# A change to a kernel

A Trainium2 kernel in Tile. Each change is traced through the code before it is run; then its result is given, and at the end why.

## The inputs

From the reference program:

~~~python
kernel_name = 'mk_prb_d1_jaxref_r4_7dc0e7'
~~~

The reference program's inputs, by name, type and shape:

~~~text
L0_attn_inputs_q: float32 [1, 4096, 256]
L0_attn_wq: float32 [256, 256]
L0_attn_bq: float32 [256]
L0_attn_aq: float32 [1]
L0_attn_wk: float32 [256, 256]
L0_attn_bk: float32 [256]
L0_attn_ak: float32 [1]
L0_attn_wv: float32 [256, 256]
L0_attn_bv: float32 [256]
L0_attn_av: float32 [1]
L0_attn_wo: float32 [256, 256]
L0_attn_bo: float32 [256]
L0_ffn_wqkv: float32 [2, 256, 1536]
L0_ffn_q_scale: float32 [2, 64]
L0_ffn_k_scale: float32 [2, 64]
L0_ffn_wo: float32 [2, 512, 256]
L0_ffn_ln_g: float32 [2, 256]
L0_ffn_ln_b: float32 [2, 256]
L0_ffn_w1: float32 [2, 256, 1364]
L0_ffn_b1: float32 [2, 1364]
L0_ffn_w2: float32 [2, 682, 256]
L0_ffn_b2: float32 [2, 256]
~~~

## The kernel

This version passes the check below. Parts that the changes do not touch are left out, as marked.

~~~python
import math
from contextlib import ExitStack
import numpy as np
import concourse.bass as bass
import concourse.tile as tile
from concourse import mybir
from concourse.masks import make_identity
from concourse._compat import with_exitstack
F32 = mybir.dt.float32
BF = mybir.dt.bfloat16
I32 = mybir.dt.int32
AF = mybir.ActivationFunctionType
ALU = mybir.AluOpType
AX = mybir.AxisListType
PSUM = bass.MemoryType.PSUM
DRAM = bass.MemoryType.DRAM
S, D, H, DH = 4096, 256, 16, 16
NT = S // 128
NG = S // 512
EPS = 1e-5
FH, FD, WIN, INNER, HID = 8, 64, 128, 512, 682
DEPTH = 2
GT = 256
NGF = S // GT
BIG = -1.0e30
QPARTS = (0, 0, 1, 1, 0, 2, 1, 2)
KPARTS = (0, 1, 0, 1, 2, 0, 2, 1)
LNC = float(np.log(np.sqrt(np.float32(D)) / np.log(np.float32(1 + D))))
EXPLN = "natural_log_exp_and_others"
LAG = 4
R_BUFS = 6
U_BUFS = 2
PRO_LIVE = 6
FFN_SHARE = 1.03
FFN_PRIO = -130
GELU_PRIO = 100
MAX_PRIO = 200
@with_exitstack
def tile_yat_attention_and_local_ffn(ctx: ExitStack, tc: tile.TileContext, io, out):
    nc = tc.nc
    (x, wq, bq, aq, wk, bk, ak, wv, bv, av, wo, bo, wqkv, q_scale, k_scale, fwo, ln_g, ln_b,
     w1, b1, w2, b2, tables, cpack, lmask, spread) = io
    V, A, G, T = nc.vector, nc.scalar, nc.gpsimd, nc.tensor
    cp = ctx.enter_context(tc.tile_pool(name="const", bufs=1))
    dp = ctx.enter_context(tc.tile_pool(name="dram", bufs=1, space=DRAM))
    ps_s = ctx.enter_context(tc.tile_pool(name="ps_s", bufs=3, space=PSUM))
    ps_v = ctx.enter_context(tc.tile_pool(name="ps_v", bufs=1, space=PSUM))
    ps_f = ctx.enter_context(tc.tile_pool(name="ps_f", bufs=1, space=PSUM))
    hq = ctx.enter_context(tc.tile_pool(name="hq", bufs=2))
    A.preload_act_table_set(EXPLN)
    vh = [hq.tile([128, NT, 17], F32, name=f"vh{i}", bufs=1) for i in range(2)]
    for v_ in vh:
        G.memset(v_[:, :, 16:17], 1.0)
    neg1 = cp.tile([3, 128], BF, name="neg1")
    G.memset(neg1, -1.0)
    pav = ps_v.tile([128, 512], F32, name="pv")
    V.memset(pav, 0.0)
    ident = cp.tile([128, 128], F32, name="ident")
    make_identity(nc, ident)
    consts = cp.tile([128, 32 + 17], F32, name="consts")
    nc.sync.dma_start(consts, cpack)
    blk16 = consts[:, 0:32].rearrange("p (c h) -> p c h", c=2)
    sred = consts[:, 32:49]
    one1 = cp.tile([128, 1], F32, name="one1")
    G.memset(one1, 1.0)
    floor = cp.tile([128, 1], F32, name="floor")
    G.memset(floor, 1.0e-9)
    tiny = cp.tile([128, 1], F32, name="tiny")
    G.memset(tiny, 1.0e-37)
    nhalf = cp.tile([128, NT, H], F32, name="nhalf")
    cneg = cp.tile([128, NT, H], F32, name="cneg")
    q_d = [[dp.tile([3, 128, S], BF, name=f"{m}_d{c}") for c in range(2)] for m in "qk"]
    v_d = dp.tile([S, D], F32, name="v_d")
    xres_d = [[dp.tile([GT, D], F32, name=f"xres{l}_{g}") for g in range(NGF)] for l in range(2)]
    xT_d = [[dp.tile([D, GT], F32, name=f"xT{l}_{g}") for g in range(NGF)] for l in range(2)]
    ff_d = [dp.tile([GT, D], F32, name=f"ff_{g}") for g in range(NGF)]
    o_d = [dp.tile([H, 16, 512], F32, name=f"o_{g}") for g in range(NG)]
    den_d = [dp.tile([H, 512], F32, name=f"den_{g}") for g in range(NG)]
    rec_d = [dp.tile([H, 512], F32, name=f"rec_{g}") for g in range(NG)]
    loaded = {}
    def load_k(h):
        c, r = h // 8, 16 * (h % 8)
        t = hq.tile([128, S], BF, name="K")
        for i, p in enumerate(KPARTS):
            nc.sync.dma_start(t[16 * i:16 * i + 16, :], q_d[1][c][p, r:r + 16, :])
        loaded[h] = t
    def load_v(h):
        nc.sync.dma_start(vh[h % 2][:, :, 0:16], v_d[:, h * 16:h * 16 + 16].rearrange("(t p) d -> p t d", p=128))
    def load_q(h, qb):
        c, r = h // 8, 16 * (h % 8)
        t = hq.tile([128, 512], BF, name="Q")
        for i, p in enumerate(QPARTS):
            nc.sync.dma_start(t[16 * i:16 * i + 16, :], q_d[0][c][p, r:r + 16, qb * 512:(qb + 1) * 512])
        loaded[h, qb] = t
    def exp_exact(t, pool):
        z, n_, p_ = (pool.tile([128, 3], F32, name=f"ex{i}") for i in range(3))
        e_ = pool.tile([128, 3], I32, name="exi")
        V.tensor_scalar(z, t, LNC, None, ALU.mult)
        V.tensor_scalar(n_, z, 1.0 / math.log(2.0), 12582912.0, ALU.mult, ALU.add)
        V.tensor_scalar(n_, n_, 12582912.0, None, ALU.subtract)
        V.scalar_tensor_tensor(z, n_, -0.693359375, z, ALU.mult, ALU.add)
        V.scalar_tensor_tensor(z, n_, 2.12194440e-4, z, ALU.mult, ALU.add)
        V.tensor_scalar(p_, z, 1.0 / 40320, 1.0 / 5040, ALU.mult, ALU.add)
        for d in (720, 120, 24, 6, 2, 1, 1):
            V.tensor_tensor(p_, p_, z, ALU.mult)
            V.tensor_scalar(p_, p_, 1.0 / d, None, ALU.add)
        V.tensor_scalar(e_, n_, 8388608.0, 1065353216.0, ALU.mult, ALU.add)
        V.tensor_tensor(t, p_, e_.bitcast(F32), ALU.mult)
    with tc.tile_pool(name="pro", bufs=1) as pp, tc.tile_pool(name="pro2", bufs=2) as p2, \
            tc.tile_pool(name="pro3", bufs=PRO_LIVE) as p3:
        X = pp.tile([128, NT, D], F32, name="X")
        xv = x.rearrange("o (t p) c -> p (o t) c", p=128)
        for i in range(NG):
            nc.sync.dma_start(X[:, 4 * i:4 * i + 4], xv[:, 4 * i:4 * i + 4])
        W, bs, sc, nsc, wn = {}, {}, {}, {}, {}
        scs = pp.tile([128, 3], F32, name="scs")
        nscs = pp.tile([128, 3], F32, name="nscs")
        for nm, w, a in (("k", wk, ak), ("q", wq, aq), ("v", wv, av)):
            W[nm] = pp.tile([128, 2, D], F32, name=f"w{nm}")
            nc.scalar.dma_start(W[nm], w.rearrange("(k p) n -> p k n", p=128))
            sc[nm] = scs[:, "kqv".index(nm):"kqv".index(nm) + 1]
            nc.scalar.dma_start(sc[nm], a.rearrange("(o n) -> o n", o=1).broadcast_to([128, 1]))
        for nm, b in (("k", bk), ("q", bq)):
            bs[nm] = pp.tile([128, 2], F32, name=f"b{nm}")
            nc.scalar.dma_start(bs[nm], b.rearrange("(c p) -> p c", p=128))
        bs["v"] = pp.tile([128, D], F32, name="bv")
        nc.scalar.dma_start(bs["v"], bv.rearrange("(o n) -> o n", o=1).broadcast_to([128, D]))
        ones = pp.tile([128, 128], F32, name="ones")
        G.memset(ones, 1.0)
        st = pp.tile([128, NT, 6], F32, name="st")
        mv = pp.tile([128, NT, 2], F32, name="mv")
        ve = pp.tile([128, NT], F32, name="ve")
        rs = pp.tile([128, NT], F32, name="rs")
        tm = pp.tile([128, NT], F32, name="tm")
        xsq = pp.tile([128, NT], F32, name="xsq")
        ns = {}
        XT = pp.tile([128, 2, S], F32, name="XT")
        XSQ = pp.tile([128, S], F32, name="XSQ")
        normed = set()
        def norm(g):
            ts = slice(4 * g, 4 * g + 4)
            for t in range(4 * g, 4 * g + 4):
                V.bn_stats(st[:, t, :], X[:, t, :])
                V.bn_aggr(mv[:, t, :], st[:, t, :])
            V.tensor_scalar(ve[:, ts], mv[:, ts, 1], EPS, None, ALU.add)
            A.activation(rs[:, ts], ve[:, ts], AF.Ln)
            A.activation(rs[:, ts], rs[:, ts], AF.Exp, scale=-0.5)
            yield
            V.tensor_tensor(tm[:, ts], rs[:, ts], rs[:, ts], ALU.mult)
            V.tensor_tensor(tm[:, ts], tm[:, ts], ve[:, ts], ALU.mult)
            V.tensor_scalar(tm[:, ts], tm[:, ts], -0.5, 1.5, ALU.mult, ALU.add)
            V.tensor_tensor(rs[:, ts], rs[:, ts], tm[:, ts], ALU.mult)
            V.tensor_tensor(tm[:, ts], rs[:, ts], rs[:, ts], ALU.mult)
            V.scalar_tensor_tensor(xsq[:, ts], mv[:, ts, 1], float(D), tm[:, ts], ALU.mult, ALU.mult)
            V.tensor_scalar(xsq[:, ts], xsq[:, ts], EPS, None, ALU.add)
            for t in range(4 * g, 4 * g + 4):
                V.tensor_scalar(X[:, t, :], X[:, t, :], mv[:, t, 0:1], rs[:, t:t + 1], ALU.subtract, ALU.mult)
            pt = ps_s.tile([128, 2, 512], F32, name="pt")
            for t in range(4):
                for c in range(2):
                    T.transpose(pt[:, c, t * 128:(t + 1) * 128], X[:, 4 * g + t, c * 128:(c + 1) * 128], ident)
            yield
            gs = slice(g * 512, (g + 1) * 512)
            A.copy(XT[:, :, gs], pt)
            for z in range(2):
                f = 2 * g + z
# ... lines 167 to 169 left out
            pt = ps_s.tile([128, 512], F32, name="pt")
            for t in range(4):
                T.matmul(pt[:, t * 128:(t + 1) * 128], lhsT=xsq[:, 4 * g + t:4 * g + t + 1].broadcast_to([128, 128]),
                         rhs=ident, start=True, stop=True)
            A.copy(XSQ[:, gs], pt)
            normed.add(g)
        def neg_recip(t):
            e = p3.tile([128, 2, 512], F32, name="e", bufs=3)
            A.activation(e, t, AF.Ln, bias=floor)
            A.activation(e, e, AF.Exp, scale=-1.0)
            yield
            V.tensor_tensor(t, t, e, ALU.mult)
            V.scalar_tensor_tensor(t, t, 2.0, e, ALU.subtract, ALU.mult)
        def yat_qk(nm, g):
            m = "qk".index(nm)
            gs = slice(g * 512, (g + 1) * 512)
            ps = ps_s.tile([128, 2, 512], F32, name="pt")
            for c in range(2):
                for k in range(2):
                    T.matmul(ps[:, c], lhsT=W[nm][:, k, c * 128:(c + 1) * 128], rhs=XT[:, k, gs],
                             start=k == 0, stop=k == 1)
            yield
            y = p3.tile([128, 2, 512], F32, name="y")
            A.activation(y, ps, AF.Square)
            t = p3.tile([128, 2, 512], F32, name="yt")
            V.scalar_tensor_tensor(t, ps, -2.0, XSQ[:, gs].unsqueeze(1).broadcast_to([128, 2, 512]), ALU.mult, ALU.add)
            yield
            for c in range(2):
                A.activation(t[:, c], t[:, c], AF.Relu, bias=wn[nm][:, c:c + 1])
            yield from neg_recip(t)
            V.tensor_tensor(y, y, t, ALU.mult)
            yield
            for c in range(2):
                A.activation(y[:, c], y[:, c], AF.Identity, bias=bs[nm][:, c:c + 1], scale=nsc[nm])
            pb = p2.tile([128, 2, 3, 512], BF, name="pb")
            V.tensor_copy(pb[:, :, 0], y)
            V.tensor_tensor(t, y, pb[:, :, 0], ALU.subtract)
            yield
            A.copy(pb[:, :, 1], t)
            V.tensor_tensor(pb[:, :, 2], t, pb[:, :, 1], ALU.subtract)
            for c in range(2):
                nc.sync.dma_start(q_d[m][c].rearrange("s p n -> p s n")[:, :, gs], pb[:, c])
            A.activation(y, y, AF.Square)
            yield
            pn = ps_f.tile([H, 512], F32, name="pf")
            for c in range(2):
                T.matmul(pn, lhsT=blk16[:, c], rhs=y[:, c], start=c == 0, stop=c == 1)
            yield
            if nm == "k":
                ns[g] = p2.tile([H, 512], F32, name="ns", bufs=3)
                A.copy(ns[g], pn)
                if g == NG - 1:
                    load_q(0, 0)
                    load_k(0)
                return
            V.tensor_tensor(ns[g], ns[g], pn, ALU.add)
            yield
            pn = ps_f.tile([128, 4, H], F32, name="pf")
            for j in range(4):
                T.transpose(pn[:, j], ns[g][:, j * 128:(j + 1) * 128], ident[0:H, 0:H])
            yield
            V.tensor_scalar(nhalf[:, 4 * g:4 * g + 4], pn, 0.5, None, ALU.mult)
            V.tensor_scalar(cneg[:, 4 * g:4 * g + 4], pn, EPS, -0.25, ALU.add, ALU.mult)
        def yat_v(g):
            ps = ps_s.tile([128, 4, D], F32, name="pt")
            for j in range(4):
                for k in range(2):
                    T.matmul(ps[:, j], lhsT=XT[:, k, (4 * g + j) * 128:(4 * g + j + 1) * 128], rhs=W["v"][:, k],
                             start=k == 0, stop=k == 1)
            yield
            y = p3.tile([128, 4, D], F32, name="y")
            A.activation(y, ps, AF.Square)
            t = p3.tile([128, 4, D], F32, name="yt")
            V.scalar_tensor_tensor(t, ps, -2.0, wn["v"].unsqueeze(1).broadcast_to([128, 4, D]), ALU.mult, ALU.add)
            yield
            for j in range(4):
                A.activation(t[:, j], t[:, j], AF.Relu, bias=xsq[:, 4 * g + j:4 * g + j + 1])
            yield from neg_recip(t.rearrange("p t d -> p (t d)").rearrange("p (a b) -> p a b", a=2))
            V.tensor_tensor(y, y, t, ALU.mult)
            V.scalar_tensor_tensor(y, y, nsc["v"], bs["v"].unsqueeze(1).broadcast_to([128, 4, D]), ALU.mult, ALU.add)
            nc.sync.dma_start(v_d[g * 512:(g + 1) * 512, :].rearrange("(t p) d -> p t d", p=128), y)
        first = norm(0)
        next(first)
        next(first)
        for nm in "kqv":
            sqw = p2.tile([128, 2, D], F32, name="sqw")
            A.activation(sqw, W[nm], AF.Square)
            pt = ps_s.tile([128, D], F32, name="pt")
            if nm == "v":
                wn[nm] = pp.tile([128, D], F32, name="wnv")
                for k in range(2):
                    T.matmul(pt, lhsT=ones, rhs=sqw[:, k], start=k == 0, stop=k == 1)
                A.copy(wn[nm], pt)
            else:
                wn[nm] = pp.tile([128, 2], F32, name=f"wn{nm}")
                for c in range(2):
                    for k in range(2):
                        T.matmul(pt[:, c:c + 1], lhsT=sqw[:, k, c * 128:(c + 1) * 128], rhs=ones[:, 0:1],
                                 start=k == 0, stop=k == 1)
                V.tensor_copy(wn[nm], pt[:, 0:2])
        exp_exact(scs, pp)
        V.tensor_scalar(nscs, scs, -1.0, None, ALU.mult)
        for i, nm in enumerate("kqv"):
            V.tensor_scalar(bs[nm], bs[nm], sc[nm], None, ALU.mult)
            nsc[nm] = nscs[:, i:i + 1]
        todo = [(None, first), (None, norm(1))]
        todo += [(0, yat_qk("k", 0))]
        for g in range(NG):
            if g + 2 < NG:
                todo.append((None, norm(g + 2)))
            if g + 1 < NG:
                todo.append((g + 1, yat_qk("k", g + 1)))
            todo += [(g, yat_qk("q", g)), (g, yat_v(g))]
        live = []
        while todo or live:
            while todo and len(live) < PRO_LIVE:
                live.append(todo.pop(0))
            for it in list(live):
                if it[0] is not None and it[0] not in normed:
                    continue
                try:
# ... lines 291 to 293 left out
    hr = ctx.enter_context(tc.tile_pool(name="hr", bufs=R_BUFS))
    hu = ctx.enter_context(tc.tile_pool(name="hu", bufs=U_BUFS))
    hp = ctx.enter_context(tc.tile_pool(name="hp", bufs=2))
    fw = ctx.enter_context(tc.tile_pool(name="fw", bufs=1))
    fa = ctx.enter_context(tc.tile_pool(name="fa", bufs=1))
    fb = ctx.enter_context(tc.tile_pool(name="fb", bufs=2))
    msk = fw.tile([128, 2, 256], F32, name="msk")
    nc.sync.dma_start(msk, lmask.rearrange("b p n -> p b n"))
    kT = fa.tile([128, 4, 3, 128], F32, name="kT")
    va = fa.tile([128, 3, INNER], F32, name="va")
    ut = fw.tile([64, 512], F32, name="ut")
    G.memset(ut, 1.0)
    def ffn():
        for l in range(DEPTH):
            wqkv_s = fw.tile([128, 2, 3 * INNER], F32, name="wqkv_s")
            nc.sync.dma_start(wqkv_s, wqkv[l].rearrange("(k p) n -> p k n", p=128))
            fwo_s = fw.tile([128, 4, D], F32, name="fwo_s")
            nc.sync.dma_start(fwo_s, fwo[l].rearrange("(k p) n -> p k n", p=128))
            w1_s = fw.tile([128, 2, 2 * HID], F32, name="w1_s")
            nc.sync.dma_start(w1_s, w1[l].rearrange("(k p) n -> p k n", p=128))
            w2_s = fw.tile([128, 6, D], F32, name="w2_s")
# ... lines 315 to 317 left out
            b1_s = fw.tile([128, 2, 6], F32, name="b1_s")
# ... lines 319 to 323 left out
            lngb = fw.tile([128, 2, 2], F32, name="lngb")
            nc.sync.dma_start(lngb[:, 0], ln_g[l].rearrange("(c p) -> p c", p=128))
            nc.sync.dma_start(lngb[:, 1], ln_b[l].rearrange("(c p) -> p c", p=128))
            scl = fw.tile([128, 4, FD], F32, name="scl")
            for i, s_ in enumerate((q_scale, k_scale)):
                for z in range(2):
                    nc.sync.dma_start(scl[:, 2 * i + z], s_[l:l + 1, :].broadcast_to([128, FD]))
            xlast = None
            G.memset(kT[:, :, 2], 0.0)
            G.memset(va[:, 2], 0.0)
            def fetch(g):
                hT = fa.tile([128, 2, GT], F32, name="hT")
                nc.sync.dma_start(hT[:, 0], xT_d[l][g][0:128, :])
                nc.sync.dma_start(hT[:, 1, 1:GT], xT_d[l][g][128:256, 0:GT - 1])
                if g:
                    nc.sync.dma_start(hT[:, 1, 0:1], xT_d[l][g - 1][128:256, GT - 1:GT])
                else:
                    G.memset(hT[:, 1, 0:1], 0.0)
                tab = fa.tile([128, 2, 4, FD], F32, name="tab")
                nc.sync.dma_start(tab, tables[g * GT:(g + 1) * GT].rearrange("(t p) f d -> p t f d", p=128))
                return hT, tab
            def rotated(src, tb, qr):
                s3 = src.rearrange("p (h d) -> p h d", h=FH)
                for z in range(2):
                    o, w = (0, 9) if z == 0 else (32, 8)
                    dst = qr[:, o:o + 128 * w].rearrange("p (f h d) -> p f h d", f=2, d=FD)[:, :, 0:FH, 0:32]
                    V.tensor_tensor(dst, s3[:, :, 32 * z:32 * z + 32].unsqueeze(1).broadcast_to([128, 2, FH, 32]),
                                    tb[:, :, 32 * z:32 * z + 32].unsqueeze(2).broadcast_to([128, 2, FH, 32]), ALU.mult)
            def turned(qr, dst):
                pt = ps_f.tile([128, 4, 128], F32, name="pf")
                for c in range(4):
                    for f in range(2):
                        o = 544 * f + c * 128
                        T.matmul(pt[:, c], lhsT=qr[:, o:o + 128], rhs=ident, is_transpose=True, start=f == 0, stop=f == 1)
                A.copy(dst, pt)
            nxt = fetch(0)
            for g in range(NGF):
                hT, tab = nxt
                xres = fa.tile([128, 2, D], F32, name="xres")
# ... lines 363 to 365 left out
                qT = fa.tile([128, 4, GT], F32, name="qT")
                rn = fb.tile([128, 2, 2, FH], F32, name="rn")
                for i in (1, 0):
                    for b in range(2):
                        slot = (2 * g + b) % 3
                        pq = ps_f.tile([128, INNER], F32, name="pf")
# ... lines 372 to 374 left out
                        sq = fa.tile([128, INNER], F32, name="fsq")
                        A.activation(sq, pq, AF.Square)
                        qr = fb.tile([128, 1152], F32, name="qr")
                        if i == 0:
                            rotated(pq, tab[:, b, 0:2], qr)
                        V.tensor_reduce(rn[:, i, b], sq.rearrange("p (h d) -> p h d", h=FH), AX.X, ALU.add)
                        if i == 1:
                            A.activation(rn[:, 1, b], rn[:, 1, b], AF.Ln, bias=tiny)
# ... lines 383 to 397 left out
                for b in range(2):
                    pv = ps_f.tile([128, INNER], F32, name="pf")
# ... lines 400 to 406 left out
                if g % 2 == 0:
                    xm = fa.tile([128, 4, D], F32, name="xm")
                oT = qT
                def looked(c):
                    P = fb.tile([128, 2, 2, 256], F32, name="P")
                    mx = fb.tile([128, 4], F32, name="mx")
                    for e in range(2):
                        r = 64 * e
                        pss = ps_f.tile([128, 2, 256], F32, name="pf")
# ... lines 416 to 431 left out
                    m3 = fb.tile([128, 3, 4], BF, name="fm3")
                    md = fb.tile([128, 4], F32, name="fmd")
# ... lines 434 to 437 left out
                    mT = fb.tile([3, 128, 4], BF, name="qr")
# ... lines 439 to 441 left out
                def summed(c):
                    P, mT = held.pop(c)
                    pT = []
                    for e in range(2):
                        pp_ = ps_f.tile([128, 4, 128], F32, name="pf")
# ... lines 447 to 452 left out
                        pT.append(fb.tile([128, 4, 128], F32, name="pT"))
                        A.activation(pT[e], pp_, AF.Exp, scale=-1.0)
                        yield 480, 0, 640
                    po = ps_f.tile([128, 2, GT], F32, name="pf")
                    for z in (1, 0):
                        for i, (j0, j1) in enumerate(((1, 3), (0, 1), (3, 4))):
                            for e in range(2):
                                lv = one1.broadcast_to([128, 64]) if z else \
                                    va[:, (2 * g + (0, -1, 1)[i]) % 3, (2 * c + e) * 64:(2 * c + e + 1) * 64]
                                o0 = 128 * (i == 2)
                                T.matmul(po[64 * e:64 * e + 64, z, o0:o0 + 128 * (j1 - j0)], lhsT=lv,
                                         rhs=pT[e][:, j0:j1].rearrange("p j n -> p (j n)"), start=i == 0, stop=i == 2)
                        if z:
                            inv = fa.tile([128, GT], F32, name="fsq")
                            A.activation(inv, po[:, 1], AF.Ln)
                            A.activation(inv, inv, AF.Exp, scale=-1.0)
                    V.tensor_tensor(oT[:, c], po[:, 0], inv, ALU.mult)
                    yield 570, 330, 1500
# ... lines 471 to 476 left out
                pw = ps_f.tile([128, 2, D], F32, name="pf")
                for b in range(2):
                    for c in range(4):
                        T.matmul(pw[:, b], lhsT=oT[:, c, b * 128:(b + 1) * 128], rhs=fwo_s[:, c], start=c == 0, stop=c == 3)
                    if b == 0:
                        yield 0, 0, 1720
                V.tensor_tensor(xm[:, 2 * (g % 2):2 * (g % 2) + 2], pw, xres, ALU.add)
                yield 0, 600, 1720
                if g % 2 == 0:
                    continue
                xh = fa.tile([128, 4, D], F32, name="gg")
                nc.sync.dma_start(xh[:, :, 0:128], xm[:, :, 0:128])
                nc.sync.dma_start(xh[1:128, :, 128:256], xm[0:127, :, 128:256])
                nc.sync.dma_start(xh[0:1, 1:4, 128:256], xm[127:128, 0:3, 128:256])
                if xlast is not None:
                    nc.sync.dma_start(xh[0:1, 0, 128:256], xlast)
                else:
                    G.memset(xh[0:1, 0, 128:256], 0.0)
                xlast = fa.tile([1, 128], F32, name="xlast")
                nc.sync.dma_start(xlast, xm[127:128, 3, 128:256])
                yield 0, 0, 0
                st = fa.tile([128, 4, 6], F32, name="fst")
                mv = fa.tile([128, 4, 2], F32, name="fmv")
# ... lines 500 to 502 left out
                rstd = fa.tile([128, 4], F32, name="frs")
                V.tensor_scalar(rstd, mv[:, :, 1], EPS, None, ALU.add)
                A.activation(rstd, rstd, AF.Ln)
                A.activation(rstd, rstd, AF.Exp, scale=-0.5)
                yield 200, 1800, 0
                hn = fa.tile([128, 4, D], F32, name="qT")
                for t in range(4):
                    V.tensor_scalar(hn[:, t], xh[:, t], mv[:, t, 0:1], rstd[:, t:t + 1], ALU.subtract, ALU.mult)
                yield 0, 1100, 0
                h2 = fa.tile([128, 2, 512], F32, name="h2")
                for c in range(2):
                    ph = ps_f.tile([128, 512], F32, name="pf")
                    for t in range(4):
                        T.transpose(ph[:, t * 128:(t + 1) * 128], hn[:, t, c * 128:(c + 1) * 128], ident)
                    V.tensor_scalar(h2[:, c], ph, lngb[:, 0, c:c + 1], lngb[:, 1, c:c + 1], ALU.mult, ALU.add)
                    yield 0, 650, 430
                gg = fa.tile([128, 6, 512], F32, name="gg")
                def up(s_, m):
                    mw = 128 if m < 5 else 42
                    pm = ps_f.tile([128, 512], F32, name="pf")
                    for k in range(2):
                        T.matmul(pm[0:mw], lhsT=w1_s[:, k, s_ * HID + m * 128:s_ * HID + m * 128 + mw],
                                 rhs=h2[:, k], start=k == 0, stop=k == 1)
                    return mw, pm
                for m in (5, 0, 1, 2, 3, 4):
                    mw, pm = up(1, m)
                    V.tensor_scalar(gg[0:mw, m], pm[0:mw], b1_s[0:mw, 1, m:m + 1], None, ALU.add)
                    yield 0, 650, 1720
                with tc.high_priority(offset=GELU_PRIO):
# ... lines 532 to 537 left out
                for m in range(6):
                    mw, pm = up(0, m)
                    dst = gg[:, m] if m < 5 else ut[0:42]
                    V.scalar_tensor_tensor(dst, pm[0:mw], b1_s[0:mw, 0, m:m + 1], gg[0:mw, m], ALU.add, ALU.mult)
                    yield 0, 650, 1720
                xo = fa.tile([128, 4, D], F32, name="qT")
                for z in range(2):
                    pw = ps_f.tile([128, 2, D], F32, name="pf")
                    for j in range(2):
                        t = 2 * z + j
                        for m in range(5):
                            T.matmul(pw[:, j], lhsT=gg[:, m, t * 128:(t + 1) * 128], rhs=w2_s[:, m], start=m == 0, stop=False)
                        T.matmul(pw[:, j], lhsT=ut[0:43, t * 128:(t + 1) * 128], rhs=w2_s[0:43, 5], start=False, stop=True)
                        if j == 0:
                            yield 0, 0, 2580
                    V.tensor_tensor(xo[:, 2 * z:2 * z + 2], pw, xm[:, 2 * z:2 * z + 2], ALU.add)
                    yield 0, 600, 2580
                if l < DEPTH - 1:
                    xoT = fa.tile([128, 2, 512], F32, name="h2")
                    for c in range(2):
                        ph = ps_f.tile([128, 512], F32, name="pf")
                        for t in range(4):
                            T.transpose(ph[:, t * 128:(t + 1) * 128], xo[:, t, c * 128:(c + 1) * 128], ident)
                        V.tensor_copy(xoT[:, c], ph)
                        yield 0, 600, 430
# ... lines 563 to 566 left out
                else:
                    for z in range(2):
                        xres = fa.tile([128, 2, D], F32, name="xres")
                        f = g - 1 + z
                        nc.sync.dma_start(xres, x[0, f * GT:(f + 1) * GT].rearrange("(t p) c -> p t c", p=128))
                        V.tensor_tensor(xo[:, 2 * z:2 * z + 2], xo[:, 2 * z:2 * z + 2], xres, ALU.add)
                        nc.sync.dma_start(ff_d[f].rearrange("(t p) c -> p t c", p=128), xo[:, 2 * z:2 * z + 2])
                    yield 0, 1200, 0
    tiles = [(h, qt) for h in range(H) for qt in range(NT)]
    quads = [(h, qb) for h in range(H) for qb in range(NT // 4)]
    state = {}
    load_v(0)
    mode = {}
    load = [0.0, 0.0]
    def paired(n):
        if n not in mode:
            mode[n] = load[0] > load[1]
            load[0] += 5400 if mode[n] else 7200
            load[1] += 6230 if mode[n] else 4660
        return mode[n]
    def scores(n):
        i, half = divmod(n, 2)
        h, qt = tiles[i]
        if half == 0 and qt == 4 and h + 1 < H:
            load_k(h + 1)
            load_v(h + 1)
        if half == 0 and qt % 4 == 0 and i // 4 + 1 < len(quads):
            load_q(*quads[i // 4 + 1])
        if half == 0:
            state[i] = hp.tile([128, 2], F32, name="mm", bufs=4)
        r_ = hr.tile([128, 2048], F32, name="r")
        Q, K = loaded[h, qt // 4], loaded[h]
        for z in range(2):
            if z:
                yield
            o = half * 2048 + z * 1024
            ps = ps_s.tile([128, 1024], F32, name="pt")
            for j in range(2):
                T.matmul(ps[:, j * 512:(j + 1) * 512], lhsT=Q[:, (qt % 4) * 128:(qt % 4 + 1) * 128],
                         rhs=K[:, o + j * 512:o + (j + 1) * 512], start=True, stop=True)
            A.activation(r_[:, z * 1024:z * 1024 + 1024], ps, AF.Square)
        V.tensor_scalar(r_, r_, nhalf[:, qt, h:h + 1], 0.5 * EPS, ALU.subtract, ALU.subtract)
        u = hu.tile([128, 2048], F32, name="u")
        state[i, half] = r_, u
        if paired(n):
            V.tensor_tensor(u[:, 0:1024], r_[:, 0:1024], r_[:, 1024:2048], ALU.mult)
    def positive(n):
        i, half = divmod(n, 2)
        r_, u = state[i, half]
        if paired(n):
            V.tensor_scalar(u[:, 1024:2048].bitcast(I32), u[:, 0:1024].bitcast(I32), 0x7FFFFFFF, None, ALU.bitwise_and)
        else:
            V.tensor_scalar(u.bitcast(I32), r_.bitcast(I32), 0x7FFFFFFF, None, ALU.bitwise_and)
    def recip(n):
        i, half = divmod(n, 2)
        h, qt = tiles[i]
        mm = state[i]
        r_, u = state[i, half]
        if paired(n):
            z = u[:, 1024:2048]
            A.activation(z, z, AF.Ln)
            A.activation(z, z, AF.Exp, scale=-2.0)
            V.scalar_tensor_tensor(z, z, cneg[:, qt, h:h + 1], u[:, 0:1024], ALU.mult, ALU.mult)
            scale = 1.0
            rv = r_.rearrange("p (s n) -> p s n", s=2)
            zv = z.unsqueeze(1).broadcast_to([128, 2, 1024])
        else:
            A.activation(u, u, AF.Ln)
            A.activation(u, u, AF.Exp, scale=-2.0)
            rv, zv, scale = r_, u, cneg[:, qt, h:h + 1]
        with tc.high_priority(offset=MAX_PRIO):
            V.tensor_tensor_reduce(rv, rv, zv, scale, mm[:, 0:1] if half else -3.0e38, ALU.mult, ALU.max,
                                   mm[:, half:half + 1])
            if half:
                m3 = hp.tile([128, 3], BF, name="m3")
                G.tensor_copy(m3[:, 0:1], mm[:, 1:2])
                G.tensor_tensor(m3[:, 1:2], mm[:, 1:2], m3[:, 0:1], ALU.subtract)
                md = hp.tile([128, 1], F32, name="md")
                G.tensor_tensor(md, mm[:, 1:2], m3[:, 0:1], ALU.subtract)
                G.tensor_tensor(m3[:, 2:3], md, m3[:, 1:2], ALU.subtract)
                mT = hp.tile([3, 128], BF, name="mT", bufs=3)
                for c_ in range(3):
                    nc.sync.dma_start(mT[c_:c_ + 1, :], m3[:, c_:c_ + 1])
                state[i, "m"] = mT
    def soft(i, half):
        h, qt = tiles[i]
        n = 2 * i + half
        r_ = state.pop((i, half))[0]
        swap = paired(n)
        for z in range(2):
            pt = ps_s.tile([128, 1024], F32, name="pt")
            for b in range(2):
                o = 1024 * z + 512 * b
                T.matmul(pt[:, 512 * b:512 * b + 512].rearrange("p (s n) -> p s n", s=4), lhsT=neg1,
                         rhs=state[i, "m"].unsqueeze(1).broadcast_to([3, 4, 128]), start=True, stop=False)
                for j in range(4):
                    T.matmul(pt[:, 512 * b + j * 128:512 * b + (j + 1) * 128], lhsT=r_[:, o + j * 128:o + (j + 1) * 128],
                             rhs=ident, is_transpose=True, start=False, stop=j == 3)
            pe = hp.tile([128, 1024], F32, name="pe", bufs=2)
            A.activation(pe, pt, AF.Exp)
            yield
            flush()
            pend.append((i, half, z, swap, pe))
        if half == 1:
            state.pop(i)
    pend = []
    def flush():
        while pend:
            i, half, z, swap, pe = pend.pop()
            h, qt = tiles[i]
            for j in range(8):
                kt = half * 16 + ((1 - z) if swap else z) * 8 + j
                first = half == 0 and z == 0 and j < 4
                last = half == 1 and z == 1 and j >= 4
                T.matmul(pav[32 * (j % 4):32 * (j % 4) + 17, (qt % 4) * 128:(qt % 4) * 128 + 128], lhsT=vh[h % 2][:, kt, :],
                         rhs=pe[:, j * 128:(j + 1) * 128], start=first, stop=last)
            if half == 1 and z == 1:
                row_done(h, qt)
    def row_done(h, qt):
        if qt % 4 != 3:
            return
        ob = hp.tile([128, 512], F32, name="ob", bufs=1)
        A.copy(ob, pav)
        if (h, qt) == tiles[-1]:
            last_rows(ob)
            return
        pr = ps_f.tile([17, 512], F32, name="pf")
        T.matmul(pr, lhsT=sred, rhs=ob, start=True, stop=True)
        orow = hp.tile([17, 512], F32, name="ob", bufs=1)
        A.copy(orow, pr)
        nc.sync.dma_start(o_d[qt // 4][h], orow[0:16])
        nc.sync.dma_start(den_d[qt // 4][h:h + 1, :], orow[16:17])
        if h == H - 1:
            if qt < NT - 1:
                finals.append(final(qt // 4))
            if qt == NT - 9:
                finals.append(final(NG - 1))
    pace = [0.0]
    def cost(a_, d_, p_):
        return p_ + 0.1 * (a_ + d_)
    fsteps = {(680, 700, 1720): 4, (0, 1900, 0): 4, (480, 0, 860): 8, (680, 2000, 1720): 4, (0, 600, 1720): 6,
              (0, 690, 860): 16, (480, 0, 640): 16, (0, 600, 430): 1, (570, 330, 1500): 8, (0, 0, 1720): 2,
# ... lines 709 to 713 left out
    def fstep():
        if not fdone[0]:
            try:
                with tc.high_priority(offset=FFN_PRIO):
                    a_, d_, p_ = next(ff)
                load[0] += a_
                load[1] += d_
                pace[0] -= cost(a_, d_, p_)
            except StopIteration:
                fdone[0] = True
    late = {}
    def late_load():
        late["wo"] = fw.tile([128, 2, D], F32, name="fwo_s")
        nc.sync.dma_start(late["wo"], wo.rearrange("(k p) n -> p k n", p=128))
        late["bo"] = fw.tile([1, D], F32, name="w2_s")
        nc.sync.dma_start(late["bo"], bo.rearrange("(o n) -> o n", o=1))
        late["spread"] = fw.tile([H, 2, 128], F32, name="wqkv_s")
        nc.sync.dma_start(late["spread"], spread.rearrange("h (c p) -> h c p", c=2))
        late["wo_last"] = fw.tile([16, D], F32, name="scl")
        nc.sync.dma_start(late["wo_last"], wo[D - 16:D, :])
        late["one"] = fw.tile([1, 128], F32, name="w1_s")
        G.memset(late["one"], 1.0)
    ov = out.rearrange("o (t p) c -> p (o t) c", p=128)
    finals = []
    def final(g):
        if not late:
            late_load()
        nh = H if g < NG - 1 else H - 1
        hw = 16 * (nh - 8)
        dn = fb.tile([128, 64], F32, name="pT")
        nc.sync.dma_start(dn[0:8 * nh], den_d[g][0:nh].rearrange("h (a n) -> (h a) n", a=8))
        on = fa.tile([128, 2, 512], F32, name="h2")
        nc.sync.dma_start(on[:, 0], o_d[g][0:8].rearrange("h d n -> (h d) n"))
        nc.sync.dma_start(on[0:hw, 1], o_d[g][8:nh].rearrange("h d n -> (h d) n"))
        fin = fa.tile([128, 4, D], F32, name="qT" if g < NG - 1 else "xm")
# ... lines 749 to 752 left out
        de = fa.tile([H, 512], F32, name="gg")
        nc.sync.dma_start(de[0:nh], rec_d[g][0:nh])
        yield
        for c, w in enumerate((128, hw)):
            pd = ps_f.tile([128, 512], F32, name="pf")
            T.matmul(pd[0:w], lhsT=late["spread"][0:nh, c, 0:w], rhs=de[0:nh], start=True, stop=True)
            V.tensor_tensor(on[0:w, c], on[0:w, c], pd[0:w], ALU.mult)
            yield
        for t2 in range(2):
            pw = ps_f.tile([128, 2, D], F32, name="pf")
            for t in range(2):
                for c, w in enumerate((128, hw)):
                    T.matmul(pw[:, t], lhsT=on[0:w, c, (2 * t2 + t) * 128:(2 * t2 + t + 1) * 128],
                             rhs=late["wo"][0:w, c], start=c == 0, stop=False)
                T.matmul(pw[:, t], lhsT=late["one"], rhs=late["bo"], start=False, stop=True)
            V.tensor_tensor(fin[:, 2 * t2:2 * t2 + 2], fin[:, 2 * t2:2 * t2 + 2], pw, ALU.add)
            yield
        if g < NG - 1:
            nc.sync.dma_start(ov[:, 4 * g:4 * g + 4], fin)
        else:
            late["fin"] = fin
    def last_rows(ob):
# ... lines 775 to 777 left out
        pr = ps_s.tile([128, 1024], F32, name="pt")
        for z, lv in ((1, sred[:, 16:17].broadcast_to([128, 16])), (0, sred[:, 0:16])):
            T.matmul(pr[0:16, 512 * z:512 * z + 512], lhsT=lv, rhs=ob, start=True, stop=True)
        iv = fa.tile([16, 512], F32, name="h2")
        V.reciprocal(iv, pr[0:16, 512:1024])
        on = fa.tile([16, 512], F32, name="gg")
        V.tensor_tensor(on, pr[0:16, 0:512], iv, ALU.mult)
        pw = ps_s.tile([128, 4, D], F32, name="pt")
        for t2 in range(2):
            for t in (2 * t2, 2 * t2 + 1):
                T.matmul(pw[:, t], lhsT=on[:, t * 128:(t + 1) * 128], rhs=late["wo_last"], start=True, stop=True)
            V.tensor_tensor(fin[:, 2 * t2:2 * t2 + 2], fin[:, 2 * t2:2 * t2 + 2], pw[:, 2 * t2:2 * t2 + 2], ALU.add)
            nc.sync.dma_start(ov[:, NT - 4 + 2 * t2:NT - 2 + 2 * t2], fin[:, 2 * t2:2 * t2 + 2])
    def step():
        if not fdone[0]:
            pace[0] += share
            while pace[0] > 0.0 and not fdone[0]:
                fstep()
        elif finals:
            try:
                next(finals[0])
            except StopIteration:
                finals.pop(0)
    NS = 2 * len(tiles)
# ... lines 802 to 823 left out
    half = np.arange(0, FD, 2, dtype=f)
# ... lines 825 to 838 left out
    blk16 = np.concatenate([p[:, None] // 16 + 8 * c == np.arange(16)[None, :] for c in range(2)], 1)
# ... lines 840 to 844 left out
    spread = np.ascontiguousarray(blk16.reshape(128, 2, 16).transpose(2, 1, 0).reshape(16, 256)).astype(f)
    return {"tables": tables, "cpack": cpack, "lmask": lmask, "spread": spread}
_INS = ["L0_attn_inputs_q", "L0_attn_wq", "L0_attn_bq", "L0_attn_aq", "L0_attn_wk", "L0_attn_bk", "L0_attn_ak",
        "L0_attn_wv", "L0_attn_bv", "L0_attn_av", "L0_attn_wo", "L0_attn_bo", "L0_ffn_wqkv", "L0_ffn_q_scale",
        "L0_ffn_k_scale", "L0_ffn_wo", "L0_ffn_ln_g", "L0_ffn_ln_b", "L0_ffn_w1", "L0_ffn_b1", "L0_ffn_w2", "L0_ffn_b2"]
_OUTS = [((1, S, D), "float32")]
def kernel(**inputs):
# ... lines 852 to 859 left out
    for name, a in given:
        arrays[f"in_{name}_dram"] = a
        args.append(nc.dram_tensor(f"in_{name}_dram", a.shape, _mybir.dt.from_np(a.dtype), kind="ExternalInput").ap())
    outs = []
    for i, (shape, dtype) in enumerate(_OUTS):
        dt = _mybir.dt.from_np(_np.dtype(dtype))
        outs.append(nc.dram_tensor(f"out_{i}_dram", shape, dt, kind="ExternalOutput").ap())
# ... lines 867 to 872 left out
~~~

## The check

Each version is built for the chip and then run in the instruction-level simulator with its race detector on. The run must end, and the outputs must be finite and agree with the reference within bounds. A version can fail by a data race, a semaphore race, a deadlock, NaN or inf, wrong values, a read of memory that it has not written, or a refusal by the build. The simulator fills memory that was never written with NaN and refuses most reads of bytes that still belong to an earlier tile. Tile gives a tile its slot at its first write; tiles of one tag take their slots in the order in which the code first writes them, while other ready work may be reordered; a deadlock over slots is found when the kernel is built. The race detector takes semaphore waits and drains, with what follows from them, as order. Queue order serves between TensorE's matmuls and transposes, except in the row-tile case below; on another engine it does not order a compute instruction's write after an earlier compute instruction's read, whatever the distance. It also counts as data races, when nothing orders them, two engines on one PSUM bank and 32-partition quadrant, reads included; two matmuls from different row tiles of one tiling mode into one bank and quadrant; and two Pool instructions in which different Q7 cores both read or both write the same 16 partitions, the cores being counted from each operand's start partition. A wait on an engine's compute instruction covers its earlier compute instructions. Most reads of SBUF or PSUM bytes last written under another tensor's name are refused, padding included.

## Change 1, to the kernel above

~~~diff
--- before.py
+++ after.py
@@ -67,8 +67,6 @@
     G.memset(floor, 1.0e-9)
     tiny = cp.tile([128, 1], F32, name="tiny")
     G.memset(tiny, 1.0e-37)
-    nhalf = cp.tile([128, NT, H], F32, name="nhalf")
-    cneg = cp.tile([128, NT, H], F32, name="cneg")
     q_d = [[dp.tile([3, 128, S], BF, name=f"{m}_d{c}") for c in range(2)] for m in "qk"]
     v_d = dp.tile([S, D], F32, name="v_d")
     xres_d = [[dp.tile([GT, D], F32, name=f"xres{l}_{g}") for g in range(NGF)] for l in range(2)]
@@ -127,6 +125,8 @@
         nc.scalar.dma_start(bs["v"], bv.rearrange("(o n) -> o n", o=1).broadcast_to([128, D]))
         ones = pp.tile([128, 128], F32, name="ones")
         G.memset(ones, 1.0)
+        spr = pp.tile([H, 2, 128], F32, name="spr")
+        nc.sync.dma_start(spr, spread.rearrange("h (c p) -> h c p", c=2))
         st = pp.tile([128, NT, 6], F32, name="st")
         mv = pp.tile([128, NT, 2], F32, name="mv")
         ve = pp.tile([128, NT], F32, name="ve")
@@ -201,6 +201,42 @@
             yield
             for c in range(2):
                 A.activation(y[:, c], y[:, c], AF.Identity, bias=bs[nm][:, c:c + 1], scale=nsc[nm])
+            A.activation(t, y, AF.Square)
+            yield
+            pn = ps_f.tile([H, 512], F32, name="pf")
+            for c in range(2):
+                T.matmul(pn, lhsT=blk16[:, c], rhs=t[:, c], start=c == 0, stop=c == 1)
+            yield
+            if nm == "k":
+                ns[g] = p2.tile([H, 512], F32, name="ns", bufs=3)
+                A.copy(ns[g], pn)
+            else:
+                V.tensor_tensor(ns[g], ns[g], pn, ALU.add)
+                yield
+                pn = ps_f.tile([128, 4, H], F32, name="pf")
+                for j in range(4):
+                    T.transpose(pn[:, j], ns[g][:, j * 128:(j + 1) * 128], ident[0:H, 0:H])
+                nn, z, w = (p2.tile([128, 4, H], F32, name=f"nn{i}") for i in range(3))
+                V.tensor_scalar(nn, pn, 0.5, 0.5 * EPS, ALU.mult, ALU.add)
+                A.activation(z, nn, AF.Ln)
+                A.activation(z, z, AF.Exp, scale=-0.5)
+                yield
+                V.tensor_tensor(w, z, z, ALU.mult)
+                V.tensor_tensor(w, w, nn, ALU.mult)
+                V.tensor_scalar(w, w, -0.5, 1.5, ALU.mult, ALU.add)
+                V.tensor_tensor(z, z, w, ALU.mult)
+                pn = ps_f.tile([H, 512], F32, name="pf")
+                for j in range(4):
+                    T.transpose(pn[:, j * 128:(j + 1) * 128], z[:, j], ident)
+                yield
+                zs = p2.tile([H, 512], F32, name="zs")
+                A.copy(zs, pn)
+                yield
+                ps = ps_s.tile([128, 2, 512], F32, name="pt")
+                for c in range(2):
+                    T.matmul(ps[:, c], lhsT=spr[:, c], rhs=zs, start=True, stop=True)
+                yield
+                V.tensor_tensor(y, y, ps, ALU.mult)
             pb = p2.tile([128, 2, 3, 512], BF, name="pb")
             V.tensor_copy(pb[:, :, 0], y)
             V.tensor_tensor(t, y, pb[:, :, 0], ALU.subtract)
@@ -209,27 +245,9 @@
             V.tensor_tensor(pb[:, :, 2], t, pb[:, :, 1], ALU.subtract)
             for c in range(2):
                 nc.sync.dma_start(q_d[m][c].rearrange("s p n -> p s n")[:, :, gs], pb[:, c])
-            A.activation(y, y, AF.Square)
-            yield
-            pn = ps_f.tile([H, 512], F32, name="pf")
-            for c in range(2):
-                T.matmul(pn, lhsT=blk16[:, c], rhs=y[:, c], start=c == 0, stop=c == 1)
-            yield
-            if nm == "k":
-                ns[g] = p2.tile([H, 512], F32, name="ns", bufs=3)
-                A.copy(ns[g], pn)
-                if g == NG - 1:
-                    load_q(0, 0)
-                    load_k(0)
-                return
-            V.tensor_tensor(ns[g], ns[g], pn, ALU.add)
-            yield
-            pn = ps_f.tile([128, 4, H], F32, name="pf")
-            for j in range(4):
-                T.transpose(pn[:, j], ns[g][:, j * 128:(j + 1) * 128], ident[0:H, 0:H])
-            yield
-            V.tensor_scalar(nhalf[:, 4 * g:4 * g + 4], pn, 0.5, None, ALU.mult)
-            V.tensor_scalar(cneg[:, 4 * g:4 * g + 4], pn, EPS, -0.25, ALU.add, ALU.mult)
+            if nm == "k" and g == NG - 1:
+                load_q(0, 0)
+                load_k(0)
         def yat_v(g):
             ps = ps_s.tile([128, 4, D], F32, name="pt")
             for j in range(4):
@@ -605,7 +623,7 @@
                 T.matmul(ps[:, j * 512:(j + 1) * 512], lhsT=Q[:, (qt % 4) * 128:(qt % 4 + 1) * 128],
                          rhs=K[:, o + j * 512:o + (j + 1) * 512], start=True, stop=True)
             A.activation(r_[:, z * 1024:z * 1024 + 1024], ps, AF.Square)
-        V.tensor_scalar(r_, r_, nhalf[:, qt, h:h + 1], 0.5 * EPS, ALU.subtract, ALU.subtract)
+        V.tensor_scalar(r_, r_, 1.0, 1.0e-9, ALU.subtract, ALU.subtract)
         u = hu.tile([128, 2048], F32, name="u")
         state[i, half] = r_, u
         if paired(n):
@@ -626,24 +644,24 @@
             z = u[:, 1024:2048]
             A.activation(z, z, AF.Ln)
             A.activation(z, z, AF.Exp, scale=-2.0)
-            V.scalar_tensor_tensor(z, z, cneg[:, qt, h:h + 1], u[:, 0:1024], ALU.mult, ALU.mult)
+            V.scalar_tensor_tensor(z, z, -0.5, u[:, 0:1024], ALU.mult, ALU.mult)
             scale = 1.0
             rv = r_.rearrange("p (s n) -> p s n", s=2)
             zv = z.unsqueeze(1).broadcast_to([128, 2, 1024])
         else:
             A.activation(u, u, AF.Ln)
             A.activation(u, u, AF.Exp, scale=-2.0)
-            rv, zv, scale = r_, u, cneg[:, qt, h:h + 1]
+            rv, zv, scale = r_, u, -0.5
         with tc.high_priority(offset=MAX_PRIO):
-            V.tensor_tensor_reduce(rv, rv, zv, scale, mm[:, 0:1] if half else -3.0e38, ALU.mult, ALU.max,
-                                   mm[:, half:half + 1])
+            V.tensor_tensor_reduce(rv, rv, zv, scale, -3.0e38, ALU.mult, ALU.max, mm[:, half:half + 1])
             if half:
                 m3 = hp.tile([128, 3], BF, name="m3")
-                G.tensor_copy(m3[:, 0:1], mm[:, 1:2])
-                G.tensor_tensor(m3[:, 1:2], mm[:, 1:2], m3[:, 0:1], ALU.subtract)
-                md = hp.tile([128, 1], F32, name="md")
-                G.tensor_tensor(md, mm[:, 1:2], m3[:, 0:1], ALU.subtract)
-                G.tensor_tensor(m3[:, 2:3], md, m3[:, 1:2], ALU.subtract)
+                md = hp.tile([128, 2], F32, name="md")
+                G.tensor_scalar(md[:, 0:1], mm[:, 0:1], mm[:, 1:2], None, ALU.max)
+                G.tensor_copy(m3[:, 0:1], md[:, 0:1])
+                G.tensor_tensor(m3[:, 1:2], md[:, 0:1], m3[:, 0:1], ALU.subtract)
+                G.tensor_tensor(md[:, 1:2], md[:, 0:1], m3[:, 0:1], ALU.subtract)
+                G.tensor_tensor(m3[:, 2:3], md[:, 1:2], m3[:, 1:2], ALU.subtract)
                 mT = hp.tile([3, 128], BF, name="mT", bufs=3)
                 for c_ in range(3):
                     nc.sync.dma_start(mT[c_:c_ + 1, :], m3[:, c_:c_ + 1])
~~~

### Trace

1. The diff, in order.
 - `nhalf`, `cneg` leave `const` (2 × 2048 B per partition).
 - `spr` [16,2,128] F32 joins pool `pro` (bufs=1), filled by DMA from `spread`.
 - `yat_qk`: the norm block moves ahead of `pb` and squares into `t`. For q it adds `nn0..nn2` and `zs` (bufs 2), one further `pf` tile, one `pt` tile and `V.tensor_tensor(y, y, ps)`.
 - The old norm block goes; `load_q(0,0)`/`load_k(0)` now follow the k DMA of the last group.
 - `scores`: immediates 1.0 and 1.0e-9.
 - `recip`: constant -0.5, both halves reduce from -3.0e38, and a Pool max joins them in `md` [128,2].

2. Algebra. Old r = s² - n/2 - EPS/2, and the result is `cneg`/r = -(n+EPS)/4/r. The new nn = (n+EPS)/2 and z = nn^-1/2, so q' = qz and s'² = s²/nn. Then r' = s'² - 1 = r/nn, and -0.5/r' = -0.5·nn/r = -(n+EPS)/4/r. The two agree. n is per query position and head, and scaling q's row alone carries it. k is not scaled: the k path only does `A.copy(ns[g], pn)`.

3. Does z reach the right rows? `z[:, j]` is [128,16]; its transpose gives [16,128] in columns j·128 of `pn` [16,512], one bank. `spr[h,c,p]` is 1 where p//16 + 8c == h, from the `blk16` reshape with `transpose(2, 1, 0)`. The matmul with K=16, M=128, N=512 into `ps[:, c]` puts z of head 8c+p//16 on partition p. `y[:, c]` has output channel c·128+p, the same head. Each matmul fills one bank.

4. Accuracy of z. Exp is off by up to 165 ULP on its measured range, per the Trainium skill's ScalarE page, roughly 2e-5. One Newton step, z(1.5 - 0.5·nn·z²), squares that to below fp32 rounding. About 1e-7 remains, doubled in s'². Rounding q' adds 6e-8 per element. The three bf16 parts carry 24 bits as before. Near s'² = 1 the score is steep, so a few rows could move; the old subtraction s² - n/2 had rounding of the same order. This remains a small risk.

5. Can r' be zero, giving Ln(0) and then 0·inf? `tensor_scalar` subtracts 1.0 first; if that yields 0, the second subtraction leaves -1e-9. Ln is -20.7, Exp(41.4) is 1e18, and the product -0.5·1e18·(-1e-9) is 5e8: finite. For |s'² - 1| of at least 6e-8 the second term is negligible. The order of the two ops is what closes this. In the paired form the product u = r0·r1 is at least 1e-18 in size, and its inverse square 1e36 is below 3.4e38; z = -0.5·1e36·1e-18 is finite as well.

6. Order over `t` and `y`. `V.tensor_tensor(y, y, t)` reads t, Identity rewrites y on ScalarE, Square writes t, the matmul reads t, and later `V.tensor_tensor(t, y, pb)` rewrites t. All are tile accesses whose RAW and WAR edges Tile tracks. `pb` takes y after the scaling for q, as intended.

7. First writers. `spr` is written whole by the DMA before the first `lhsT=spr[:, c]`. `nn` is written from all 64 columns of `pn`, z from nn, w from z·z. `zs` is written whole. `ns[g]`: k(g) precedes q(g) in `live`, so its step 7 (`A.copy`) comes before q's step 7. `md[:, 0:1]` is written by the Pool max before its readers, `md[:, 1:2]` before `m3[:, 2:3]`.

8. Generator timing, assuming the left-out lines 291-293 call `next` and drop a finished entry. Steps are: norm 4 (one `yield` stands in the left-out lines 167-169), k 8, q 13, v 4. Round 1 live: first, n1, k0, n2, k1, q0. Round 7: k0 and q0 both write `pn`; round 8: k0 copies ns0, q0 adds. Round 9: k1 writes its `pn`, then q0 writes its transposed `pn`. Round 10: k1 copies ns1, q0 transposes z, k2 writes `pn`. Round 12: q0 writes its `ps`; round 14 q0 ends. Round 18: k3 copies ns3.

9. Does `pf` with one slot lock? In round 9 q0's second `pn` waits for k1's reader `A.copy(ns[1], pn)`. That needs an `ns` slot; of three only ns0 is taken, so it proceeds. A cycle needs ns(g), ns(g+1), ns(g+2) all held while k(g+3) holds `pf`. q0's transposes of ns0 are written in round 9 and ns3 in round 18; q1 reaches its transposes near round 14. In the middle, q2's step 8 falls in round 20, with ns3 made and ns4 not yet. No cycle. The last groups have fewer partners.

10. Do `pt`, `y`, `nn`, `zs` or `pb` lock? The reader of q's new `pt` is `V.tensor_tensor(y, y, ps)`, which needs no new slot. A live generator holds one `y` and one `yt`, at most six in all, with six slots each. The readers of `zs` need a `pt` slot, whose holders are freed by y/yt writes with slots available, by norm's XT or XSQ copy, by the `wn` copies or by the multiply. `nn*` are freed by the z transposes, which need `pf`, free per step 9. `pb` is freed by copies and DMAs already runnable.

11. Space in the prologue, in bytes. const: 256+512+224+96 = 1088. hq: vh 4352, K 16384, Q 2048 = 22784. pro: X 32768, XT 32768, XSQ 16384, W 6144, bv 1024, wnv 1024, ones 512, spr 1024, st 768, mv 256, four [128,NT] 512, small tiles 320 = 93504. pro2: pb 12288, ns 6144, sqw 4096, nn 1536, zs 4096 = 28160. pro3: e 12288, y 24576, yt 24576 = 61440. Total 206976 against about 208 KiB: about 5,900 spare. PSUM stays 6+1+1 = 8 banks.

12. Loads. `load_q(0,0)` reads columns 0..511 written by q0, ended long before k7. `load_k(0)` follows k7's own DMAs, so every column of `q_d[1][0]` has been written in code order. Other `load_q` calls come after the prologue loop.

13. Main phase operands. The immediates replace pointers. The half-0 reduce writes `mm[:, 0:1]`, half 1 writes `mm[:, 1:2]`, and `max` of both is the row maximum the chained form gave. Pool operands are SBUF, start at partition 0 and keep each core on its own partitions; Tile adds the waits. `V.tensor_tensor(y, y, ps)` has a single PSUM input.

14. Weighing. No race, unwritten read or slot cycle appears. The riskiest access is q0's second `pn` behind k1's, closed by the free `ns` slot for `A.copy(ns[g], pn)`. What remains is rounding near the singularity and modest space headroom. The forecast is a pass.

Verdict before the run: it passes the check (chance of passing: 77 in 100).

### Result

The version passed the check.

## Why change 1 passed

A near version produced NaN or inf:

~~~text
NonfiniteError: dt.float32@u_35511_set+1024:[[2048, 128], [1, 1024]]_acted has 1 nonfinite elements, 0.000762939453125%
~~~

From that version to this one:

~~~diff
--- before.py
+++ after.py
@@ -624,5 +624,5 @@
                          rhs=K[:, o + j * 512:o + (j + 1) * 512], start=True, stop=True)
             A.activation(r_[:, z * 1024:z * 1024 + 1024], ps, AF.Square)
-        V.tensor_scalar(r_, r_, 1.0, None, ALU.subtract)
+        V.tensor_scalar(r_, r_, 1.0, 1.0e-9, ALU.subtract, ALU.subtract)
         u = hu.tile([128, 2048], F32, name="u")
         state[i, half] = r_, u
~~~

The rescaling puts the pole of the score at s'² = 1, a value that fp32 hits exactly. There `V.tensor_scalar(r_, r_, 1.0, None, ALU.subtract)` leaves 0. In the paired form one zero factor makes that one element of the product `u[:, 0:1024]` zero, `positive` copies it into `z = u[:, 1024:2048]`, and `A.activation(z, z, AF.Ln)` meets it.

The message fits: it names 1024 elements at offset 1024 of `u`, and 0.000762939453125% of 128 × 1024 is exactly 1 element. It does not say whether Ln or Exp was caught; Ln is likely.

The passing line `V.tensor_scalar(r_, r_, 1.0, 1.0e-9, ALU.subtract, ALU.subtract)` subtracts 1.0 first, so an exact zero becomes -1e-9. The other order would lose 1e-9 beside a value near 1. Two such factors still give 1e-18, whose inverse square 1e36 stays below 3.4e38; the result is 5e8, finite. The deciding rule, that a non-finite intermediate fails, comes from the check and the message; the zero follows from the code. The old kernel also subtracted its second term, `0.5 * EPS`, after `nhalf`.

On a chip. No chip run of this version is shown, and a pass in the simulator leaves that open.

The trace in hindsight. The forecast was right. Step 5 decided it: it asked about Ln(0), followed both forms, and closed them by the order of the two subtractions. Its 5e8, 1e18 and 1e36 recount correctly.

One claim there is false: "For |s'² - 1| of at least 6e-8 the second term is negligible". At 6e-8 the 1e-9 is about 1.7% of the difference, so the score moves by about that much there.

The space total of step 11 recounts to 206976 bytes with about 5,900 spare. Step 8 rests on left-out loop lines; the end of step 9 ("The last groups have fewer partners") is a guess. The result settles the doubts about accuracy and slot cycles for these inputs.

To carry over. When a rescaling moves the pole of a reciprocal to a constant such as 1.0, check what Ln receives when the fp32 difference is exactly zero, that the small offset is applied after the cancelling subtraction, and that the product of two such values survives an inverse square.
